# A change to a kernel

A Trainium2 kernel in raw Bass. Each change is traced through the code before it is run; then its result is given, and at the end why.

## The inputs

From the reference program:

~~~python
kernel_name = 'mk_recurrent_d1_jaxref_r8_4167d1'
~~~

The reference program's inputs, by name, type and shape:

~~~text
L0_attn_x: float32 [2, 1024, 128]
L0_attn_W_qkv: float32 [4, 128, 3072]
L0_attn_W_r: float32 [4, 128, 1024]
L0_attn_W_o: float32 [4, 1024, 128]
L0_attn_u: float32 [16, 64]
L0_attn_v: float32 [16, 64]
L0_attn_ln1_g: float32 [4, 128]
L0_attn_ln1_b: float32 [4, 128]
L0_attn_W_ff1: float32 [4, 128, 512]
L0_attn_b_ff1: float32 [4, 512]
L0_attn_W_ff2: float32 [4, 512, 128]
L0_attn_b_ff2: float32 [4, 128]
L0_attn_ln2_g: float32 [4, 128]
L0_attn_ln2_b: float32 [4, 128]
L0_ffn_w_router: float32 [8, 128]
L0_ffn_w_up: float32 [8, 512, 128]
L0_ffn_b_up: float32 [8, 512]
L0_ffn_w_down: float32 [8, 128, 512]
L0_ffn_b_down: float32 [8, 128]
~~~

## The kernel

This version passes the check below. Parts that the changes do not touch are left out, as marked.

~~~python
from contextlib import ExitStack
import concourse.bass as bass
from concourse import mybir
LAYERS, BATCH, SEQ, D, HEADS, DH, FF = 4, 2, 1024, 128, 16, 64, 512
EXPERTS, UP = 8, 512
PAIRS = HEADS // 2
KT = SEQ // 128
HALF = 512
TOK = BATCH * SEQ
MX_TILES = 32
PROJ = [("k", 0), ("k", 1), ("q", 0), ("q", 1)]
PROJ_AT = {6: 0, 8: 1, 11: 2, 13: 3}
MX_AT = ["", "", "", "bc", "abc", "ab", "abc", "ab", "abc", "ab", "abc", "ab", "abc", "ab", "abc", "ab"]
POOL_BOTH = (4, 6, 10, 12, 14)
DONE = 8 * (HEADS - 2)
RC_AT = 7
SPLIT_AT = 4
EXP0 = 64
TAIL_AT = 1
SUM_AT = 9
def build(nc, a, out_t):
    f32 = mybir.dt.float32
    f32r = mybir.dt.float32r
    ALU = mybir.AluOpType
    ACT = mybir.ActivationFunctionType
    AX = mybir.AxisListType.X
    SCALE = DH ** -0.5
    EPS = 1e-5
    ctx = ExitStack()
    with ctx:
        def sb(name, shape, dt=f32):
            return ctx.enter_context(nc.sbuf_tensor(name, shape, dt))
        def sem(name):
            return ctx.enter_context(nc.semaphore(name))
        xn_dram = nc.dram_tensor("xn_scratch", [BATCH + 1, D, SEQ], f32).ap()
        g_dram = nc.dram_tensor("gate_scratch", [BATCH, D, SEQ], f32).ap()
        route_dram = nc.dram_tensor("route_scratch", [EXPERTS, TOK], f32).ap()
        v_dram = nc.dram_tensor("v_scratch", [KT, 128, HEADS * DH], f32).ap()
        c_dram = nc.dram_tensor("c_scratch", [HEADS, 2, SEQ], f32).ap()
        rowsum_dram = nc.dram_tensor("rowsum_scratch", [PAIRS, 2, SEQ], f32).ap()
        ident = sb("ident", [128, 128])
        r_hi = sb("r_hi", [D, SEQ], f32r)
# ... lines 43 to 120 left out
        bank = [ctx.enter_context(nc.psum_tensor(f"bank{i}", [128, HALF], f32)) for i in range(4)]
        mxp = ctx.enter_context(nc.psum_tensor("mxp", [128, 2, HALF], f32))
        pv = ctx.enter_context(nc.psum_tensor("pv", [128, HALF], f32))
        pj = ctx.enter_context(nc.psum_tensor("pj", [128, HALF], f32))
# ... lines 125 to 151 left out
        wraw_in, w_split, proj = sem("w_raw_loaded"), sem("w_split"), sem("projected")
        hi_done, lo_done = sem("proj_hi_done"), sem("proj_lo_done")
        k2_rows, qm_rows, score_tiles = sem("k2_written"), sem("qm_written"), sem("score_tiles_written")
        v_in = [sem("v_slot_loaded0"), sem("v_slot_loaded1")]
        m_chain, split_chain = sem("m_chain"), sem("w_hi_done")
        mx_mm, mx_red, m_split = sem("max_tile"), sem("max_reduced"), sem("max_split")
        m_row = [sem("m_rows0"), sem("m_rows1")]
        st_done, exp_done, pv_done = sem("scores"), sem("exps"), sem("pv_step")
# ... lines 160 to 166 left out
        SEEDS = [(exp_done, EXP0 + 4), (pv_done, 2), (add_done[0], 2), (add_done[1], 2), (sum_cp, 1), (pv_ev, 1),
# ... lines 168 to 173 left out
        def _(sp):
# ... lines 175 to 189 left out
            def expert_weights(s, e):
                sp.dma_start(e_up[s], a["w_upT"][e]).then_inc(e_in[s], 16)
                sp.dma_start(e_dn[s], a["w_downT"][e].rearrange("(c p) d -> p c d", p=128)).then_inc(e_in[s], 16)
                sp.dma_start(bias_e[:, s, :], a["bias_e"][e]).then_inc(e_in[s], 16)
            def load_c_weights(l, wk, u, wr, v):
                sp.dma_start(wk, a["W_k"][l]).then_inc(cw_in, 16)
                sp.dma_start(u, a["u"].broadcast_to([128, SEQ])).then_inc(cw_in, 16)
                sp.dma_start(wr, a["W_r_next"][l]).then_inc(cw_in, 16)
                sp.dma_start(v, a["v"].broadcast_to([128, SEQ])).then_inc(cw_in, 16)
# ... lines 199 to 217 left out
            sp.dma_start(hT[:, :], xn_dram[0]).then_inc(h_in, 16)
            def load_w(m, l, p):
                sp.wait_ge(w_split, m + 1)
                sp.wait_ge(seeded, 1)
                sp.dma_start(w_raw[:, 0:2, :], a["W_qkv"][l, :, 0:2 * SEQ].rearrange(
                    "d (t a n) -> d t a n", t=2, n=128)[:, :, p, :]).then_inc(wraw_in, 16)
                sp.dma_start(w_raw[:, 2, :], a["W_r"][l].rearrange("d (a n) -> d a n", n=128)[:, p, :]).then_inc(wraw_in, 16)
            def raw(x):
                return x.bitcast(f32)
            def k2_tile(m, s, c_rows=None):
                sp.wait_ge(lo_done, 4 * m + 2)
                for h in range(2):
                    sp.dma_start(raw(k2[0:64, s, h, :]), raw(kq_hi[64 * h:64 * h + 64, 0, :])).then_inc(k2_rows, 16)
                    if c_rows:
                        c_rows(h)
            def qm_tile(m):
                sp.wait_ge(lo_done, 4 * m + 4)
                sp.wait_ge(mx_mm, 32 * m + 1)
                for h in range(2):
                    sp.dma_start(raw(qm[0:64, h, :]), raw(kq_hi[64 * h:64 * h + 64, 1, :])).then_inc(qm_rows, 16)
            def rest_tiles(s):
                for h in range(2):
                    hs = slice(64 * h, 64 * h + 64)
                    sp.dma_start(raw(k1[0:64, s, h, :]), raw(kq_hi[hs, 0, :])).then_inc(score_tiles, 16)
                    sp.dma_start(raw(k1[64:128, s, h, :]), raw(kq_lo[hs, 0, :])).then_inc(score_tiles, 16)
                    sp.dma_start(raw(q1[0:64, s, h, :]), raw(kq_hi[hs, 1, :])).then_inc(score_tiles, 16)
                    sp.dma_start(raw(q1[64:128, s, h, :]), raw(kq_hi[hs, 1, :])).then_inc(score_tiles, 16)
                    sp.dma_start(raw(q2[0:64, s, h, :]), raw(kq_lo[hs, 1, :])).then_inc(score_tiles, 16)
            def load_v(g, m, p, s):
                sp.dma_start(v_slot[:, s, :, :], v_dram.rearrange(
                    "t k (a n) -> k t a n", n=128)[:, :, p, :]).then_inc(v_in[s], 16)
            def m_rows(m, s, half):
                sp.wait_ge(m_split, 2 * m + half + 1)
                for h in range(2):
                    for i in range(2):
                        sp.dma_start(raw(q2[66 + i:67 + i, s, h, half * HALF:(half + 1) * HALF]),
                                     raw(m_hl[:, half, h, i, :])).then_inc(m_row[half], 16)
            def store_sums(n, p):
                sp.wait_ge(sum_cp, 2 * n + 3)
                sp.wait_ge(seeded, 1)
                for h in range(2):
                    sp.dma_start(rowsum_dram.rearrange("a h n -> h a n")[h, p, :], srow[64 * h:64 * h + 1, :]).then_inc(sum_out, 16)
            def unit(g, l, p, s, prev=True, proj2=True, nxt=True):
                n = g * PAIRS + p
                if nxt:
                    qm_tile(n + 1)
                if proj2:
                    load_w(n + 2, l, p + 2)
                if nxt:
                    sp.wait_ge(pv_done, 16 * n + 2)
                    rest_tiles(1 - s)
                    load_v(g, n + 1, p + 1, 1 - s)
                if prev:
                    store_sums(n - 1, p - 1)
                if nxt:
                    m_rows(n + 1, 1 - s, 0)
                if proj2:
                    sp.wait_ge(st_done, 32 * n + 33)
                    k2_tile(n + 2, s, c_from_dram(p + 2, s))
                if nxt:
                    m_rows(n + 1, 1 - s, 1)
            def c_from_dram(p, s):
                return lambda h: sp.dma_start(raw(k2[64:66, s, h, :]), c_dram[2 * p + h]).then_inc(k2_rows, 16)
            sp.wait_ge(down_done, 4 * EXPERTS + 2)
            for i in range(2):
                sp.dma_start(raw(k2[66:68, i, :, :]), raw(qm[64:66, :, :])).then_inc(ones_in, 16)
                sp.dma_start(raw(q2[64:66, i, :, :]), raw(qm[64:66, :, :])).then_inc(ones_in, 16)
            with sp.Fori(0, BATCH) as b:
                with sp.Fori(0, LAYERS) as l:
                    g = b * LAYERS + l
                    load_w(g * PAIRS, l, 0)
                    sp.wait_ge(f2_mm, 2 * g + 1)
                    sp.wait_ge(seeded, 1)
                    sp.dma_start(st_rT, a["rT"]).then_inc(layer_in, 16)
                    load_w(g * PAIRS + 1, l, 1)
                    sp.dma_start(st_wv, a["W_qkv"][l, :, 2 * SEQ:3 * SEQ]).then_inc(layer_in, 16)
                    sp.wait_ge(gfin, 1)
                    sp.wait_ge(seeded, 1)
                    sp.dma_start(w_o[:, :, :], a["W_o"][l].rearrange("(a p) d -> p a d", p=128)).then_inc(weights_in, 16)
                    sp.dma_start(w_f1[:, :], a["W_ff1"][l]).then_inc(weights_in, 16)
                    sp.dma_start(w_f2[:, :, :], a["W_ff2"][l].rearrange("(c p) d -> p c d", p=128)).then_inc(weights_in, 16)
                    sp.wait_ge(ln_out, 4 * g + 4)
                    sp.wait_ge(seeded, 1)
                    sp.dma_start(par[:, :], a["par"][l]).then_inc(weights_in, 16)
                    sp.wait_ge(ones_in, 64)
                    k2_tile(g * PAIRS, 0)
                    qm_tile(g * PAIRS)
                    sp.wait_ge(c_lo_done, 2 * g + 2)
                    sp.wait_ge(c_hi_done, 2 * g + 2)
                    for h in range(2):
                        sp.dma_start(raw(k2[64:66, 0, h, :]), raw(c_hl[h:h + 1, :, :])).then_inc(k2_rows, 16)
                    rest_tiles(0)
                    sp.dma_start(c_dram[:, 0, :], raw(c_hl[:, 0, :])).then_inc(c_out, 16)
                    sp.dma_start(c_dram[:, 1, :], raw(c_hl[:, 1, :])).then_inc(c_out, 16)
                    sp.wait_ge(c_out, 32 * g + 32)
                    sp.wait_ge(g_out, 16 * BATCH)
                    sp.wait_ge(res_out, 16 * b + 16)
                    m_rows(g * PAIRS, 0, 0)
                    for i in range(4):
                        sp.wait_ge(v_out[i], 32 * g + 32)
                    load_v(g, g * PAIRS, 0, 0)
                    k2_tile(g * PAIRS + 1, 1, c_from_dram(1, 1))
                    m_rows(g * PAIRS, 0, 1)
                    with sp.Fori(0, 1) as p:
                        unit(g, l, p, 0, prev=False)
                    with sp.Fori(0, 2) as j:
                        unit(g, l, j * 2 + 1, 1)
                        unit(g, l, j * 2 + 2, 0)
                    with sp.Fori(5, 6) as p:
                        unit(g, l, p, 1)
                    with sp.Fori(6, 7) as p:
                        unit(g, l, p, 0, proj2=False)
                    with sp.Fori(7, 8) as p:
                        unit(g, l, p, 1, proj2=False, nxt=False)
                    sp.wait_ge(sum_out, 32 * (g * PAIRS + 7) + 1)
                    sp.dma_start(rc[0:DONE, :], rowsum_dram.rearrange("a h (c n) -> (a h c) n", n=128)[0:DONE, :]).then_inc(rc_in, 16)
                    sp.wait_ge(rc_done, 2 * g + 1)
                    sp.dma_start(raw(rrow[0:HEADS - 2, :]), raw(rc_hi[0:DONE, :])).then_inc(rrow_in, 16)
                    sp.dma_start(raw(rrow[HEADS:2 * HEADS - 2, :]), raw(rc_lo[0:DONE, :])).then_inc(rrow_in, 16)
                    store_sums(g * PAIRS + 7, 7)
                    sp.wait_ge(sum_out, 32 * (g * PAIRS + 8) + 1)
                    sp.dma_start(rc[DONE:128, :], rowsum_dram.rearrange("a h (c n) -> (a h c) n", n=128)[DONE:128, :]).then_inc(rc_in, 16)
                    sp.wait_ge(rc_done, 2 * g + 2)
                    sp.dma_start(raw(rrow_last[0:2, :]), raw(rc_hi[DONE:128, :])).then_inc(rrow_last_in, 16)
                    sp.dma_start(raw(rrow_last[2:4, :]), raw(rc_lo[DONE:128, :])).then_inc(rrow_last_in, 16)
                    sp.wait_ge(op_done, 2 * g + 3)
                    sp.wait_ge(seeded, 1)
                    load_c_weights(l + 1, st_wk, st_u, st_wr, st_v)
                sp.wait_ge(f2_mm, 2 * b * LAYERS + 2 * LAYERS + 1)
                sp.wait_ge(seeded, 1)
                sp.dma_start(st_x, a["xT"].rearrange("d (b n) -> d b n", b=BATCH)[:, b, :]).then_inc(fin_in, 16)
# ... lines 349 to 358 left out
        def _(pe):
            def ln(H, half):
                for i in range(4):
                    t = half * 4 + i
                    last = nc.tensor.transpose(mxp[:, half, i * 128:(i + 1) * 128], xT[:, t * 128:(t + 1) * 128], ident[:, :])
                last.then_inc(ln_t, 1)
            def ln_back(H, half):
                pe.wait_ge(ln_y, H + 1)
                for i in range(4):
                    last = nc.tensor.transpose(mxp[:, half, i * 128:(i + 1) * 128], yT[:, half * 4 + i, :], ident[:, :])
                last.then_inc(ln_b, 1)
# ... lines 370 to 380 left out
            for t in range(16):
                last = nc.tensor.matmul(mxp[:, 0, t * EXPERTS:(t + 1) * EXPERTS], xn[:, t * 128:(t + 1) * 128],
                                        w_rt[:, :], start=True, stop=True)
            last.then_inc(lg_done, 1)
            pe.wait_ge(route_g, 1)
# ... lines 386 to 391 left out
            with pe.Fori(0, EXPERTS // 2) as ep:
                for s in range(2):
                    e = ep * 2 + s
                    def up(tc):
                        ts = slice(tc * HALF, (tc + 1) * HALF)
                        for f in range(4):
                            pe.wait_ge(gelu_done, (e * 4 + tc) * 4 + f + 1)
                            fs = slice(f * 128, (f + 1) * 128)
                            nc.tensor.matmul(bank[f][:, :], e_w[s][0][:, fs], xn_hi[:, ts], start=True, stop=False)
                            nc.tensor.matmul(bank[f][:, :], e_w[s][0][:, fs], xn_lo[:, ts], start=False, stop=False)
                            nc.tensor.matmul(bank[f][:, :], e_w[s][1][:, fs], xn_hi[:, ts], start=False, stop=True)\
                                .then_inc(up_done, 1)
                    def down(tc):
                        pe.wait_ge(mo_acc, e * 4 + tc + 7)
                        pe.wait_ge(glo_done, (e * 4 + tc) * 4 + 4)
                        hi, lo = e_hid[tc % 2]
                        for f in range(4):
                            fs = slice(HALF + f * 128, HALF + (f + 1) * 128)
                            nc.tensor.matmul(acc_bank[tc % 2][:, :], e_w[s][0][:, fs], hi[:, f, :], start=(f == 0), stop=False)
                            nc.tensor.matmul(acc_bank[tc % 2][:, :], e_w[s][0][:, fs], lo[:, f, :], start=False, stop=False)
                            last = nc.tensor.matmul(acc_bank[tc % 2][:, :], e_w[s][1][:, fs], hi[:, f, :],
                                                    start=False, stop=(f == 3))
                        last.then_inc(down_done, 1)
                    pe.wait_ge(ew_split, e * 2 + 2)
# ... lines 416 to 420 left out
            def project(m, i, after=(), dst=pj):
                kind, c = PROJ[i]
                if i in after:
                    pe.wait_ge(lo_done, 4 * m + i)
                cols = slice(c * HALF, (c + 1) * HALF)
                w = 1 if kind == "k" else 0
                ops = [(w_hi, w, h_hi), (w_hi, w, h_lo), (w_lo, w, h_hi)]
                if kind == "k":
                    ops += [(w_hi, 2, r_hi), (w_hi, 2, r_lo), (w_lo, 2, r_hi)]
                for j, (wt, k, x) in enumerate(ops):
                    last = nc.tensor.matmul(dst[:, :], wt[:, k, :], x[:, cols], start=(j == 0), stop=(j == len(ops) - 1))
                last.then_inc(proj, 1)
            def max_tile(m, s, t):
                if t == 0:
                    pe.wait_ge(k2_rows, 64 * m + 65)
                    pe.wait_ge(qm_rows, 32 * m + 33)
                half, h, j, c = t // 16, t // 8 % 2, t // 2 % 4, t % 2
                pe.wait_ge(mx_red, 32 * m + t + 1)
                w = qm[0:66, h, half * HALF:(half + 1) * HALF].rearrange("p (q j) -> p j q", j=4)[:, j, :]
                nc.tensor.matmul(mxp[:, c, :], w, k2[0:66, s, h, c * HALF:(c + 1) * HALF],
                                 start=True, stop=True).then_inc(mx_mm, 1)
            def scores(n, s, i):
                half, kt, h = i // 16, i // 2 % 8, i % 2
                if i % 16 == 0:
                    pe.wait_ge(m_row[half], 64 * n + 65)
                    pe.wait_ge(score_tiles, 160 * n + 161)
                pe.wait_ge(exp_done, EXP0 + 32 * n + i + 1)
                ks, qs = slice(kt * 128, (kt + 1) * 128), slice(half * HALF, (half + 1) * HALF)
                nc.tensor.matmul(bank[i % 4][:, :], k1[:, s, h, ks], q1[:, s, h, qs], start=True, stop=False)
                nc.tensor.matmul(bank[i % 4][:, :], k2[0:68, s, h, ks], q2[0:68, s, h, qs],
                                 start=False, stop=True).then_inc(st_done, 1)
            def sums(n, half):
                for h in range(2):
                    pe.wait_ge(add_done[h], 16 * n + 8 * half + 10)
                    last = nc.tensor.matmul(pj[64 * h:64 * h + 64, :], ones[:, :], acc[:, half, h, :], start=True, stop=True)
                last.then_inc(sum_mm, 1)
            def unit(g, p, s, prev=True, proj2=True, nxt=True):
                n = g * PAIRS + p
                t = 0
                for step in range(16):
                    half, kt = step // 8, step % 8
                    tiles = MX_AT[step] if nxt else ""
                    if proj2 and step in PROJ_AT:
                        i = PROJ_AT[step]
                        if i == 0:
                            pe.wait_ge(w_split, n + 4)
                            pe.wait_ge(sum_cp, 2 * n + 1)
                        if i == 2:
                            pe.wait_ge(sum_cp, 2 * n + 2)
                        project(n + 2, i, after=(1, 3))
                    if "a" in tiles:
                        max_tile(n + 1, 1 - s, t)
                        t += 1
                    if step < 15:
                        scores(n, s, 2 * step + 2)
                        scores(n, s, 2 * step + 3)
                    elif nxt:
                        scores(n + 1, 1 - s, 0)
                        scores(n + 1, 1 - s, 1)
                    if "b" in tiles:
                        max_tile(n + 1, 1 - s, t)
                        t += 1
                    if kt == 0:
                        pe.wait_ge(pv_ev, 2 * n + half + 1)
                    if step == 0:
                        pe.wait_ge(v_in[s], 8 * n - 8 * s + 16)
                    for h in range(2):
                        i = 2 * step + h
                        pe.wait_ge(exp_done, EXP0 + 32 * n + i + 5)
                        last = nc.tensor.matmul(pv[64 * h:64 * h + 64, :], v_slot[:, s, kt, 64 * h:64 * h + 64],
                                                probs[:, i % 4, :], start=(kt == 0), stop=(kt == 7))
                    last.then_inc(pv_done, 1)
                    if "c" in tiles:
                        max_tile(n + 1, 1 - s, t)
                        t += 1
                    if prev and step == TAIL_AT:
                        if nxt:
                            pe.wait_ge(lo_done, 4 * n + 8)
                        pe.wait_ge(sum_cp, 2 * n)
                        sums(n - 1, 1)
                    if step == SUM_AT:
                        if proj2:
                            pe.wait_ge(lo_done, 4 * n + 10)
                        pe.wait_ge(sum_cp, 2 * n + 1)
                        sums(n, 0)
            with pe.Fori(0, BATCH) as b:
                with pe.Fori(0, LAYERS) as l:
                    g = b * LAYERS + l
                    n0 = g * PAIRS
                    pe.wait_ge(ln_out, 4 * g + 4)
                    pe.wait_ge(w_split, n0 + 2)
                    for i in range(4):
                        if i < 2:
                            pe.wait_ge(hh_done, 2 * g + i + 1)
                            pe.wait_ge(hl_done, 2 * g + i + 1)
                        project(n0, i, dst=first_bank[i])
                    pe.wait_ge(layer_in, 32 * g + 32)
                    pe.wait_ge(wc_done, g + 1)
                    for half in range(2):
                        hs = slice(half * HALF, (half + 1) * HALF)
                        nc.tensor.matmul(bank[half][0:HEADS, :], wku[:, :], hT[:, hs], start=True, stop=False)
                        nc.tensor.matmul(bank[half][0:HEADS, :], wrv[:, :], st_rT[:, hs], start=False, stop=True)\
                            .then_inc(c_mm, 1)
                    pe.wait_ge(wv_split, g + 1)
                    t = 0
                    for i in range(16):
                        if i >= 4:
                            pe.wait_ge(v_ev, 16 * g + i - 3)
                        b_i = (i + 2) % 4
                        if i in (2, 3):
                            pe.wait_ge(c_lo_done, 2 * g + i - 1)
                        if i in (0, 1):
                            pe.wait_ge(lo_done, 4 * n0 + i + 3)
                        ks, cs = slice((i // 2) * 128, (i // 2 + 1) * 128), slice((i % 2) * HALF, (i % 2 + 1) * HALF)
                        nc.tensor.matmul(bank[b_i][:, :], h_hi[:, ks], wv_hi[:, cs], start=True, stop=False)
                        nc.tensor.matmul(bank[b_i][:, :], h_hi[:, ks], wv_lo[:, cs], start=False, stop=False)
                        nc.tensor.matmul(bank[b_i][:, :], h_lo[:, ks], wv_hi[:, cs], start=False, stop=True).then_inc(v_mm, 1)
                        if i >= 4:
                            for _ in range(2):
                                max_tile(n0, 0, t)
                                t += 1
                    pe.wait_ge(w_split, n0 + 3)
                    for i in range(4):
                        pe.wait_ge(lo_done, 4 * (n0 + 1) + max(i - 1, 0))
                        project(n0 + 1, i, dst=acc_bank[1 - i % 2])
                        for _ in range(2):
                            max_tile(n0, 0, t)
                            t += 1
                    pe.wait_ge(v_ev, 16 * g + 16)
                    pe.wait_ge(lo_done, 4 * (n0 + 1) + 4)
                    scores(n0, 0, 0)
                    scores(n0, 0, 1)
                    with pe.Fori(0, 1) as p:
                        unit(g, p, 0, prev=False)
                    with pe.Fori(0, 2) as j:
                        unit(g, j * 2 + 1, 1)
                        unit(g, j * 2 + 2, 0)
                    with pe.Fori(5, 6) as p:
                        unit(g, p, 1)
                    with pe.Fori(6, 7) as p:
                        unit(g, p, 0, proj2=False)
                    with pe.Fori(7, 8) as p:
                        unit(g, p, 1, proj2=False, nxt=False)
                    pe.wait_ge(sum_cp, 2 * (n0 + 7) + 2)
                    sums(n0 + 7, 1)
                    pe.wait_ge(rrow_in, 32 * g + 32)
                    pe.wait_ge(exp_done, EXP0 + 32 * (n0 + PAIRS) + 4)
                    for i in range(2 * PAIRS + 3):
                        if i < 2 * PAIRS:
                            if i >= 4:
                                pe.wait_ge(vec_norm, 2 * PAIRS * g + i - 3)
                            hs = slice((i % 2) * HALF, (i % 2 + 1) * HALF)
                            if i < 2 * PAIRS - 2:
                                nc.tensor.matmul(bank[i % 4][:, :], sel[:, i // 2, :], rrow[:, hs],
                                                 start=True, stop=True).then_inc(bc_mm, 1)
                            else:
                                if i == 2 * PAIRS - 2:
                                    pe.wait_ge(rrow_last_in, 32 * g + 32)
                                nc.tensor.matmul(bank[i % 4][:, :], sel_last[:, :], rrow_last[:, hs],
                                                 start=True, stop=True).then_inc(bc_mm, 1)
                        if i == 3:
                            pe.wait_ge(weights_in, 64 * g + 64)
                            pe.wait_ge(sum_cp, 2 * (n0 + PAIRS) + 1)
                            pe.wait_ge(pv_ev, 2 * (n0 + PAIRS) + 1)
                        if i >= 3:
                            o = i - 3
# ... lines 587 to 592 left out
                    H = 4 * g + 4
# ... lines 594 to 596 left out
                    def ff1(half):
                        pe.wait_ge(ln_out, H + half + 1)
                        for f in range(4):
                            if half:
                                pe.wait_ge(f1_act, 8 * g + f + 1)
                            nc.tensor.matmul(bank[f][:, :], w_f1[:, f * 128:(f + 1) * 128],
                                             hT[:, half * HALF:(half + 1) * HALF], start=True, stop=True).then_inc(f1_mm, 1)
                    def ff2(half):
                        pe.wait_ge(f1_act, 8 * g + 4 * half + 4)
                        hs = slice(half * HALF, (half + 1) * HALF)
                        for f in range(4):
                            last = nc.tensor.matmul(acc_bank[half][:, :], w_f2[:, f, :], hid[:, f, hs], start=(f == 0), stop=(f == 3))
                        last.then_inc(f2_mm, 1)
# ... lines 610 to 622 left out
        def _(act):
            def ln(H, half, out, scale=1.0, bias=0.0):
                act.wait_ge(ln_var, H + 1)
                nc.scalar.activation(rs_l[:, :], var4[:, :], ACT.Ln).then_inc(act_chain, 1)
                act.wait_ge(act_chain, H + 1)
                nc.scalar.activation(rs_y[:, :], rs_l[:, :], ACT.Exp, scale=-0.5).then_inc(ln_rs, 1)
            def ln_finish(H, half, out, scale=1.0, bias=0.0):
                act.wait_ge(ln_b, H + 1)
                nc.scalar.activation(out, mxp[:, half, :], ACT.Identity, scale=scale, bias=bias).then_inc(ln_out, 1)
# ... lines 632 to 662 left out
            def hi_half(m, i, src=pj):
                kq, c = i // 2, i % 2
                if i == 0:
                    act.wait_ge(k2_rows, 64 * m + 1)
                    act.wait_ge(qm_rows, 32 * m + 1)
                    act.wait_ge(score_tiles, 160 * m + 1)
                act.wait_ge(proj, 4 * m + i + 2)
                nc.scalar.activation(kq_hi[:, kq, c * HALF:(c + 1) * HALF], src[:, :], ACT.Copy).then_inc(hi_done, 1)
            def unit(g, p, prev=True, proj2=True):
                n = g * PAIRS + p
                for step in range(16):
                    act.wait_ge(pv_done, 16 * n + step + 1)
                    for h in range(2):
                        act.wait_ge(add_done[h], 16 * n + step + 1)
                        i = 2 * step + h
                        act.wait_ge(st_done, 32 * n + i + 2)
                        nc.scalar.activation(probs[:, i % 4, :], bank[i % 4][:, :], ACT.Exp, scale=SCALE).then_inc(exp_done, 1)
                    if prev and step == 0:
                        evacuate(n - 1, p - 1, 1)
                    if step == 8:
                        evacuate(n, p, 0)
                    if proj2 and step in PROJ_AT:
                        hi_half(n + 2, PROJ_AT[step])
                    if prev and step == TAIL_AT + 1:
                        sum_copy(n - 1, 1)
                    if step == SUM_AT + 1:
                        sum_copy(n, 0)
            def evacuate(n, p, half):
                act.wait_ge(pv_done, 16 * n + 8 * half + 10)
                nc.scalar.activation(big[:, bass.ds(p * SEQ + half * HALF, HALF)], pv[:, :], ACT.Copy).then_inc(pv_ev, 1)
            def sum_copy(n, half):
                act.wait_ge(sum_mm, 2 * n + half + 4)
                if half == 0:
                    act.wait_ge(sum_out, 32 * n + 1)
                nc.scalar.activation(srow[:, half * HALF:(half + 1) * HALF], pj[:, :], ACT.Copy).then_inc(sum_cp, 1)
# ... lines 698 to 701 left out
            with act.Fori(0, BATCH) as b:
                with act.Fori(0, LAYERS) as l:
                    g = b * LAYERS + l
                    n0 = g * PAIRS
                    act.wait_ge(h_in, b * 16 + 16)
                    act.wait_ge(ln_out, 4 * g + 4)
# ... lines 708 to 710 left out
                    for i in range(4):
                        hi_half(n0, i, first_bank[i])
                    for half in range(2):
                        act.wait_ge(c_mm, 2 * g + half + 1)
                        nc.scalar.activation(c_hl[:, 0, half * HALF:(half + 1) * HALF], bank[half][0:HEADS, :], ACT.Copy)\
                            .then_inc(c_hi_done, 1)
                    for i in range(16):
                        t, c = i // 2, i % 2
                        act.wait_ge(v_mm, 16 * g + i + 1)
                        if t >= 4 and c == 0:
                            act.wait_ge(v_out[t % 4], 32 * g + 16)
                        nc.scalar.activation(st_val[t % 4][:, c * HALF:(c + 1) * HALF], bank[(i + 2) % 4][:, :],
# ... lines 723 to 726 left out
                    for i in range(4):
                        hi_half(n0 + 1, i, acc_bank[1 - i % 2])
                    with act.Fori(0, 1) as p:
                        unit(g, p, prev=False)
                    with act.Fori(0, 4) as j:
                        unit(g, j + 1)
                    with act.Fori(5, 6) as p:
                        unit(g, p)
                    with act.Fori(6, 7) as p:
                        unit(g, p, proj2=False)
                    with act.Fori(7, 8) as p:
                        unit(g, p, proj2=False)
                    evacuate(n0 + 7, 7, 1)
                    sum_copy(n0 + 7, 1)
                    H = 4 * g + 4
                    act.wait_ge(weights_in, 64 * g + 64)
                    for half in range(2):
                        ln(H + half, half, None)
                    def relu(half):
                        hs = slice(half * HALF, (half + 1) * HALF)
                        for f in range(4):
                            act.wait_ge(f1_mm, 8 * g + 4 * half + f + 1)
                            nc.scalar.activation(hid[:, f, hs], bank[f][:, :], ACT.Relu, bias=par[:, 5 + f:6 + f])\
                                .then_inc(f1_act, 1)
                    def ff_out(half):
                        act.wait_ge(f2_mm, 2 * g + half + 2)
                        nc.scalar.activation(xT[:, half * HALF:(half + 1) * HALF], acc_bank[half][:, :], ACT.Identity,
                                             bias=par[:, 4:5]).then_inc(x2_done, 1)
# ... lines 755 to 765 left out
        def _(dve):
            def ln(H, half, chain):
                def link(ins, k):
                    ins.then_inc(dve_chain, 1)
                    dve.wait_ge(dve_chain, H * 6 + k)
# ... lines 771 to 805 left out
            def rlink(ins):
                rch[0] += 1
                ins.then_inc(wc_chain, 1)
                dve.wait_ge(wc_chain, rch[0])
# ... lines 810 to 829 left out
            def c_weights(g, base, wk, u, wr, v):
                dve.wait_ge(cw_in, 64 * g + 64)
                for i, (w, uv, o) in enumerate(((wk, u, wku), (wr, v, wrv))):
                    nc.vector.tensor_tensor(w, w, uv, ALU.mult).then_inc(wc_chain, 1)
                    dve.wait_ge(wc_chain, base + i + 1)
                    last = nc.vector.tensor_reduce(o[:, :], w.rearrange("p (h d) -> p h d", d=DH), AX, ALU.add)
                last.then_inc(wc_done, 1)
            c_weights(0, WC0, *c_first)
            RC = WC0 + 2
            def gelu_lo(s, u, tc):
                for f in range(4):
                    dve.wait_ge(ghi_done, u * 4 + f + 1)
                    nc.vector.tensor_tensor(e_hid[tc % 2][1][:, f, :], e_h[tc % 2][:, f, :],
                                            e_hid[tc % 2][0][:, f, :].bitcast(f32), ALU.subtract).then_inc(glo_done, 1)
            def add_expert(s, u, tc):
                ts = slice(tc * HALF, (tc + 1) * HALF)
                dve.wait_ge(down_done, u + 3)
                dve.wait_ge(mo_acc, u + 8)
                nc.vector.scalar_tensor_tensor(e_tmp, acc_bank[tc % 2][:, :], bias_e[:, s, 4:5], gate_b[s][:, ts],
                                               op0=ALU.add, op1=ALU.mult).then_inc(wc_chain, 1)
                dve.wait_ge(wc_chain, u + RC + 1)
                nc.vector.tensor_tensor(gacc[:, ts], gacc[:, ts], e_tmp, ALU.add).then_inc(mo_acc, 1)
            def expert(s, ep, e, first=False):
                dve.wait_ge(e_in[s], ep * 48 + 48)
                for tc in range(4):
                    gelu_lo(s, e * 4 + tc, tc)
                    if tc > 0:
                        if tc == 1:
                            dve.wait_ge(gate_in[s], ep * 16 + 16)
                        add_expert(s, e * 4 + tc - 1, tc - 1)
                    elif not first:
                        add_expert(1 - s, e * 4 - 1, 3)
# ... lines 862 to 869 left out
            def reciprocals(g, part, rows):
                dve.wait_ge(rc_in, 32 * g + 16 * part + 16)
                nc.vector.reciprocal(rcp[rows, :], rc[rows, :]).then_inc(rc_chain, 1)
                dve.wait_ge(rc_chain, 4 * g + 2 * part + 1)
                nc.vector.tensor_copy(rc_hi[rows, :], rcp[rows, :]).then_inc(rc_chain, 1)
                dve.wait_ge(rc_chain, 4 * g + 2 * part + 2)
                nc.vector.tensor_tensor(rc_lo[rows, :], rcp[rows, :], rc_hi[rows, :].bitcast(f32), ALU.subtract).then_inc(rc_done, 1)
            def lo_half(m, i, src=pj):
                kq, c = i // 2, i % 2
                cs = slice(c * HALF, (c + 1) * HALF)
                dve.wait_ge(hi_done, 4 * m + i + 1)
                nc.vector.tensor_tensor(kq_lo[:, kq, cs], src[:, :], kq_hi[:, kq, cs].bitcast(f32), ALU.subtract)\
                    .then_inc(lo_done, 1)
            def max_reduce(m, t):
                half, h, j, c = t // 16, t // 8 % 2, t // 2 % 4, t % 2
                dve.wait_ge(mx_mm, 32 * m + t + 2)
                nc.vector.reduce_max(mx[:, half, h, j, c:c + 1], mxp[:, c, :], AX).then_inc(mx_red, 1)
                if t % 16 == 15:
                    dve.wait_ge(mx_red, 32 * m + t + 3)
                    nc.vector.tensor_tensor(mx_all[:, half, :, :], mx[:, half, :, :, 0], mx[:, half, :, :, 1],
                                            ALU.max).then_inc(m_chain, 1)
                    dve.wait_ge(m_chain, 4 * m + 2 * half + 1)
                    dve.wait_ge(m_row[half], 64 * m + 1)
                    nc.vector.tensor_scalar(m_hl[:, half, :, 0, :], mx_all[:, half, :, :], -1.0, None, ALU.mult).then_inc(m_chain, 1)
                    dve.wait_ge(m_chain, 4 * m + 2 * half + 2)
                    nc.vector.scalar_tensor_tensor(m_hl[:, half, :, 1, :], mx_all[:, half, :, :], -1.0,
                                                   m_hl[:, half, :, 0, :].bitcast(f32), op0=ALU.mult,
                                                   op1=ALU.subtract).then_inc(m_split, 1)
            def unit(g, p, proj2=True, nxt=True):
                n = g * PAIRS + p
                t = 0
                for step in range(16):
                    half, kt = step // 8, step % 8
                    tiles = MX_AT[step] if nxt else ""
                    for _ in range(len(tiles) - ("c" in tiles)):
                        max_reduce(n + 1, t)
                        t += 1
                    pr, ac = probs[:, 2 * step % 4, :], acc[:, half, 0, :]
                    if step not in POOL_BOTH:
                        dve.wait_ge(exp_done, EXP0 + 32 * n + 2 * step + 5)
                    if kt == 0:
                        dve.wait_ge(sum_mm, 2 * n + half + 2)
                        nc.vector.tensor_copy(ac, pr).then_inc(add_done[0], 1)
                    elif step not in POOL_BOTH:
                        dve.wait_ge(add_done[0], 16 * n + step + 2)
                        nc.vector.tensor_tensor(ac, ac, pr, ALU.add).then_inc(add_done[0], 1)
                    if proj2 and step in PROJ_AT:
                        lo_half(n + 2, PROJ_AT[step])
                    if not nxt and step == RC_AT:
                        reciprocals(g, 0, slice(0, DONE))
                    if "c" in tiles:
                        max_reduce(n + 1, t)
                        t += 1
            with dve.Fori(0, BATCH) as b:
                with dve.Fori(0, LAYERS) as l:
                    g = b * LAYERS + l
                    n0 = g * PAIRS
                    for half in range(2):
                        hs = slice(half * HALF, (half + 1) * HALF)
                        dve.wait_ge(hh_done, 2 * g + half + 1)
                        nc.vector.tensor_tensor(h_lo[:, hs], hT[:, hs], h_hi[:, hs].bitcast(f32), ALU.subtract).then_inc(hl_done, 1)
                    for i in range(4):
                        lo_half(n0, i, first_bank[i])
                    for half in range(2):
                        dve.wait_ge(c_hi_done, 2 * g + half + 1)
                        hs = slice(half * HALF, (half + 1) * HALF)
                        nc.vector.tensor_tensor(c_hl[:, 1, hs], bank[half][0:HEADS, :], c_hl[:, 0, hs].bitcast(f32), ALU.subtract)\
                            .then_inc(c_lo_done, 1)
                    for t in range(24):
                        max_reduce(n0, t)
                    for i in range(4):
                        lo_half(n0 + 1, i, acc_bank[1 - i % 2])
                        max_reduce(n0, 24 + 2 * i)
                        max_reduce(n0, 25 + 2 * i)
                    with dve.Fori(0, 3) as j:
                        unit(g, j * 2)
                        unit(g, j * 2 + 1)
                    with dve.Fori(6, 7) as p:
                        unit(g, p, proj2=False)
                    with dve.Fori(7, 8) as p:
                        unit(g, p, proj2=False, nxt=False)
                    for i in range(2 * PAIRS):
                        if i == 2 * PAIRS - 6:
                            dve.wait_ge(rrow_in, 32 * g + 32)
                            reciprocals(g, 1, slice(96, 128))
                        if i == 2 * PAIRS - 2:
                            dve.wait_ge(pv_ev, 2 * (n0 + PAIRS) + 1)
                        v = vecT[:, i // 2, (i % 2) * HALF:(i % 2 + 1) * HALF]
                        dve.wait_ge(bc_mm, 2 * PAIRS * g + i + 1)
                        nc.vector.tensor_tensor(v, bank[i % 4][:, :], v, ALU.mult).then_inc(vec_norm, 1)
                    for half in range(2):
                        hs = slice(half * HALF, (half + 1) * HALF)
                        dve.wait_ge(op_done, 2 * g + half + 2)
                        nc.vector.tensor_tensor(xT[:, hs], acc_bank[half][:, :], hT[:, hs], ALU.add).then_inc(x1_done, 1)
                    for k in range(2):
                        for half in range(2):
                            ln(4 * g + 4 + 2 * k + half, half, None)
                        if k == 0:
                            c_weights(g + 1, RC + 4 * EXPERTS + 2 * g, st_wk, st_u, st_wr, st_v)
                dve.wait_ge(ln_out, 4 * b * LAYERS + 4 * LAYERS + 4)
                dve.wait_ge(fin_in, b * 32 + 32)
                nc.vector.tensor_tensor(st_out, hT[:, :], st_wv, ALU.mult).then_inc(fin_done, 1)
                dve.wait_ge(fin_done, 2 * b + 3)
                nc.vector.tensor_tensor(st_out, st_out, st_x, ALU.add).then_inc(fin_done, 1)
        @block.gpsimd
        def _(pool):
# ... lines 976 to 998 left out
            def split_w(m):
                pool.wait_ge(wraw_in, 32 * m + 32)
                pool.wait_ge(proj, 4 * m + 1)
                nc.gpsimd.tensor_tensor(w_hi[:, :, :], w_raw[:, :, :], zeros[:, 0:384].rearrange("p (a n) -> p a n", a=3),
                                        ALU.add).then_inc(split_chain, 1)
                pool.wait_ge(split_chain, m + 1)
                nc.gpsimd.tensor_tensor(w_lo[:, :, :], w_raw[:, :, :], w_hi[:, :, :].bitcast(f32), ALU.subtract)\
                    .then_inc(w_split, 1)
            def unit(g, p, split2):
                n = g * PAIRS + p
                for step in range(16):
                    half, kt = step // 8, step % 8
                    if step in POOL_BOTH:
                        pool.wait_ge(exp_done, EXP0 + 32 * n + 2 * step + 5)
                        pool.wait_ge(add_done[0], 16 * n + step + 2)
                        nc.gpsimd.tensor_tensor(acc[:, half, 0, :], acc[:, half, 0, :], probs[:, 2 * step % 4, :],
                                                ALU.add).then_inc(add_done[0], 1)
                    pool.wait_ge(exp_done, EXP0 + 32 * n + 2 * step + 6)
                    pr, ac = probs[:, (2 * step + 1) % 4, :], acc[:, half, 1, :]
                    if kt == 0:
                        pool.wait_ge(sum_mm, 2 * n + half + 2)
                        nc.gpsimd.tensor_tensor(ac, pr, zeros[:, :], ALU.add).then_inc(add_done[1], 1)
                    else:
                        pool.wait_ge(add_done[1], 16 * n + step + 2)
                        nc.gpsimd.tensor_tensor(ac, ac, pr, ALU.add).then_inc(add_done[1], 1)
                    if split2 and step == SPLIT_AT:
                        split_w(n + 2)
            with pool.Fori(0, BATCH) as b:
                with pool.Fori(0, LAYERS) as l:
# ... lines 1028 to 1037 left out
                    with pool.Fori(0, 3) as j:
                        unit(g, j * 2, True)
                        unit(g, j * 2 + 1, True)
                    with pool.Fori(6, 7) as p:
                        unit(g, p, False)
                    with pool.Fori(7, 8) as p:
                        unit(g, p, False)
def position_encoding(np):
    pos = np.arange(SEQ - 1, -1, -1, dtype=np.float32)
    freq = np.float32(1.0) / np.power(np.float32(10000.0), np.arange(0, D, 2, dtype=np.float32) / np.float32(D))
    ang = pos[:, None] * freq[None, :].astype(np.float32)
    return np.ascontiguousarray(np.concatenate([np.sin(ang), np.cos(ang)], axis=-1).T.astype(np.float32))
def kernel(**inputs):
# ... lines 1051 to 1060 left out
    sel_last = np.tile(np.repeat(np.eye(2, dtype=np.float32), 64, axis=1), (2, 1))
# ... lines 1062 to 1083 left out
    }
    nc = bacc.Bacc("TRN2", target_bir_lowering=False, num_devices=1)
    args = {k: nc.dram_tensor("in_" + k, v.shape, _mybir.dt.from_np(v.dtype), kind="ExternalInput").ap()
            for k, v in arrays.items()}
    out = nc.dram_tensor("out_T", (D, TOK), _mybir.dt.float32, kind="ExternalOutput").ap()
# ... lines 1089 to 1092 left out
~~~

## The check

Each version is built for the chip and then run in the instruction-level simulator with its race detector on. The run must end, and the outputs must be finite and agree with the reference within bounds. A version can fail by a data race, a semaphore race, a deadlock, NaN or inf, wrong values, a read of memory that it has not written, or a refusal by the build. The simulator fills memory that was never written with NaN and refuses most reads of bytes that still belong to an earlier tile. The race detector takes semaphore waits and drains, with what follows from them, as order. Queue order serves between TensorE's matmuls and transposes, except in the row-tile case below; on another engine it does not order a compute instruction's write after an earlier compute instruction's read, whatever the distance. It also counts as data races, when nothing orders them, two engines on one PSUM bank and 32-partition quadrant, reads included; two matmuls from different row tiles of one tiling mode into one bank and quadrant; and two Pool instructions in which different Q7 cores both read or both write the same 16 partitions, the cores being counted from each operand's start partition. A wait on an engine's compute instruction covers its earlier compute instructions. Most reads of SBUF or PSUM bytes last written under another tensor's name are refused, padding included.

## Change 1, to the kernel above

~~~diff
--- before.py
+++ after.py
@@ -11,6 +11,8 @@
 PROJ = [("k", 0), ("k", 1), ("q", 0), ("q", 1)]
 PROJ_AT = {6: 0, 8: 1, 11: 2, 13: 3}
 MX_AT = ["", "", "", "bc", "abc", "ab", "abc", "ab", "abc", "ab", "abc", "ab", "abc", "ab", "abc", "ab"]
+FIRST_MX_AT = ["abc", "abc", "abc", "abc", "abcc", "",
+               "abc", "abcc", "abc", "abc", "abcc", "abc", "abc", "abc", "abc", "abc"]
 POOL_BOTH = (4, 6, 10, 12, 14)
 DONE = 8 * (HEADS - 2)
 RC_AT = 7
@@ -261,11 +263,12 @@
                 n = g * PAIRS + p
                 if nxt:
                     qm_tile(n + 1)
-                if proj2:
+                if proj2 and prev:
                     load_w(n + 2, l, p + 2)
-                if nxt:
+                if nxt and prev:
                     sp.wait_ge(pv_done, 16 * n + 2)
                     rest_tiles(1 - s)
+                if nxt:
                     load_v(g, n + 1, p + 1, 1 - s)
                 if prev:
                     store_sums(n - 1, p - 1)
@@ -317,6 +320,9 @@
                         sp.wait_ge(v_out[i], 32 * g + 32)
                     load_v(g, g * PAIRS, 0, 0)
                     k2_tile(g * PAIRS + 1, 1, c_from_dram(1, 1))
+                    sp.wait_ge(lo_done, 4 * (g * PAIRS + 1) + 4)
+                    rest_tiles(1)
+                    load_w(g * PAIRS + 2, l, 2)
                     m_rows(g * PAIRS, 0, 1)
                     with sp.Fori(0, 1) as p:
                         unit(g, l, p, 0, prev=False)
@@ -456,10 +462,11 @@
                 last.then_inc(sum_mm, 1)
             def unit(g, p, s, prev=True, proj2=True, nxt=True):
                 n = g * PAIRS + p
-                t = 0
+                queue = iter([(n + 1, 1 - s, t) for t in range(MX_TILES)] if prev else
+                             [(n, s, t) for t in range(16, MX_TILES)] + [(n + 1, 1 - s, t) for t in range(MX_TILES)])
                 for step in range(16):
                     half, kt = step // 8, step % 8
-                    tiles = MX_AT[step] if nxt else ""
+                    tiles = (MX_AT[step] if prev else FIRST_MX_AT[step]) if nxt else ""
                     if proj2 and step in PROJ_AT:
                         i = PROJ_AT[step]
                         if i == 0:
@@ -469,8 +476,7 @@
                             pe.wait_ge(sum_cp, 2 * n + 2)
                         project(n + 2, i, after=(1, 3))
                     if "a" in tiles:
-                        max_tile(n + 1, 1 - s, t)
-                        t += 1
+                        max_tile(*next(queue))
                     if step < 15:
                         scores(n, s, 2 * step + 2)
                         scores(n, s, 2 * step + 3)
@@ -478,8 +484,7 @@
                         scores(n + 1, 1 - s, 0)
                         scores(n + 1, 1 - s, 1)
                     if "b" in tiles:
-                        max_tile(n + 1, 1 - s, t)
-                        t += 1
+                        max_tile(*next(queue))
                     if kt == 0:
                         pe.wait_ge(pv_ev, 2 * n + half + 1)
                     if step == 0:
@@ -490,9 +495,8 @@
                         last = nc.tensor.matmul(pv[64 * h:64 * h + 64, :], v_slot[:, s, kt, 64 * h:64 * h + 64],
                                                 probs[:, i % 4, :], start=(kt == 0), stop=(kt == 7))
                     last.then_inc(pv_done, 1)
-                    if "c" in tiles:
-                        max_tile(n + 1, 1 - s, t)
-                        t += 1
+                    for _ in range(tiles.count("c")):
+                        max_tile(*next(queue))
                     if prev and step == TAIL_AT:
                         if nxt:
                             pe.wait_ge(lo_done, 4 * n + 8)
@@ -535,7 +539,7 @@
                         nc.tensor.matmul(bank[b_i][:, :], h_hi[:, ks], wv_hi[:, cs], start=True, stop=False)
                         nc.tensor.matmul(bank[b_i][:, :], h_hi[:, ks], wv_lo[:, cs], start=False, stop=False)
                         nc.tensor.matmul(bank[b_i][:, :], h_lo[:, ks], wv_hi[:, cs], start=False, stop=True).then_inc(v_mm, 1)
-                        if i >= 4:
+                        if i >= 8:
                             for _ in range(2):
                                 max_tile(n0, 0, t)
                                 t += 1
@@ -543,9 +547,6 @@
                     for i in range(4):
                         pe.wait_ge(lo_done, 4 * (n0 + 1) + max(i - 1, 0))
                         project(n0 + 1, i, dst=acc_bank[1 - i % 2])
-                        for _ in range(2):
-                            max_tile(n0, 0, t)
-                            t += 1
                     pe.wait_ge(v_ev, 16 * g + 16)
                     pe.wait_ge(lo_done, 4 * (n0 + 1) + 4)
                     scores(n0, 0, 0)
@@ -895,15 +896,15 @@
                     nc.vector.scalar_tensor_tensor(m_hl[:, half, :, 1, :], mx_all[:, half, :, :], -1.0,
                                                    m_hl[:, half, :, 0, :].bitcast(f32), op0=ALU.mult,
                                                    op1=ALU.subtract).then_inc(m_split, 1)
-            def unit(g, p, proj2=True, nxt=True):
+            def unit(g, p, prev=True, proj2=True, nxt=True):
                 n = g * PAIRS + p
-                t = 0
+                queue = iter([(n + 1, t) for t in range(MX_TILES)] if prev else
+                             [(n, t) for t in range(16, MX_TILES)] + [(n + 1, t) for t in range(MX_TILES)])
                 for step in range(16):
                     half, kt = step // 8, step % 8
-                    tiles = MX_AT[step] if nxt else ""
-                    for _ in range(len(tiles) - ("c" in tiles)):
-                        max_reduce(n + 1, t)
-                        t += 1
+                    tiles = (MX_AT[step] if prev else FIRST_MX_AT[step]) if nxt else ""
+                    for _ in range(len(tiles) - tiles.count("c")):
+                        max_reduce(*next(queue))
                     pr, ac = probs[:, 2 * step % 4, :], acc[:, half, 0, :]
                     if step not in POOL_BOTH:
                         dve.wait_ge(exp_done, EXP0 + 32 * n + 2 * step + 5)
@@ -917,9 +918,8 @@
                         lo_half(n + 2, PROJ_AT[step])
                     if not nxt and step == RC_AT:
                         reciprocals(g, 0, slice(0, DONE))
-                    if "c" in tiles:
-                        max_reduce(n + 1, t)
-                        t += 1
+                    for _ in range(tiles.count("c")):
+                        max_reduce(*next(queue))
             with dve.Fori(0, BATCH) as b:
                 with dve.Fori(0, LAYERS) as l:
                     g = b * LAYERS + l
@@ -935,15 +935,14 @@
                         hs = slice(half * HALF, (half + 1) * HALF)
                         nc.vector.tensor_tensor(c_hl[:, 1, hs], bank[half][0:HEADS, :], c_hl[:, 0, hs].bitcast(f32), ALU.subtract)\
                             .then_inc(c_lo_done, 1)
-                    for t in range(24):
+                    for t in range(16):
                         max_reduce(n0, t)
                     for i in range(4):
                         lo_half(n0 + 1, i, acc_bank[1 - i % 2])
-                        max_reduce(n0, 24 + 2 * i)
-                        max_reduce(n0, 25 + 2 * i)
-                    with dve.Fori(0, 3) as j:
-                        unit(g, j * 2)
-                        unit(g, j * 2 + 1)
+                    with dve.Fori(0, 1) as p:
+                        unit(g, p, prev=False)
+                    with dve.Fori(1, 6) as p:
+                        unit(g, p)
                     with dve.Fori(6, 7) as p:
                         unit(g, p, proj2=False)
                     with dve.Fori(7, 8) as p:
~~~

### Trace

1. The hunks, in order.
 - `FIRST_MX_AT` is a new table of max-tile places for a group's first unit.
 - SP `unit`: with `prev=False`, `load_w(n + 2)`, the `pv_done` wait and `rest_tiles` are dropped. `load_v` stays (w_raw, k1, q1, q2, v_slot).
 - SP prologue: adds a wait on `lo_done`, then `rest_tiles(1)` and `load_w(n0 + 2)`, ahead of `m_rows(n0, 0, 1)`.
 - PE `unit`: tiles come from a queue, which in the first unit holds tiles 16..31 of n and then 32 of n+1 (mxp, mx_mm).
 - PE prologue: max tiles start at v step `i >= 8`, and none stand beside `project(n0 + 1, ...)`.
 - DVE `unit`: the same queue. DVE prologue: 16 reduces instead of 32. Loops become 0..1, 1..6, 6, 7.

2. Tile counts. `FIRST_MX_AT` has lengths 3,3,3,3,4,0,3,4,3,3,4,3,3,3,3,3. Running totals are 12 after step 3, 16 after step 4, 16 after step 5, 23 after step 7, 33 after step 10 and 48 after step 15. The queue holds 16 + 32 = 48. The v loop issues 2 tiles for each of i = 8..15, which is 16, and `for t in range(16)` reduces 16. `MX_AT` sums to 2 + 6·3 + 6·2 = 32. Every n therefore still gets 32 tiles in order, and the bases 32·m in `mx_mm` and `mx_red` hold.

3. Does DVE take tiles in PE's order? PE puts a, b, then the c's into a step. DVE takes `len(tiles) - tiles.count("c")` first, then the c's. For "abcc" this is 2 + 2 on both sides. `max_tile` waits on `mx_red, 32 * m + t + 1`, while `max_reduce` waits on `mx_mm, 32 * m + t + 2`. The seed lines are partly left out; the `qm_tile` wait 32m+1 and the t+3 wait after a reduce imply seeds of 1 and 2, so tile t needs tile t−2 reduced. In "abcc" the first c needs a and the second needs b, both reduced before DVE's add. No cycle arises within a step.

4. Are tiles 16..31 of n0 early enough? Scores i = 16 are issued at PE step 7 (2·7+2) and wait on `m_row[1], 64 * n + 65`. Tile 31 of n0 is the second c of step 4. DVE step 4 is in `POOL_BOTH`, so DVE has no add there. It reduces tile 31, does the split and raises `m_split` to 2n0+2. SP is standing at `m_rows(n0, 0, 1)` and sends the rows. Before that, PE steps 0..4 need only scores up to i = 11, which use half 0. This closes.

5. Is SP held there while something earlier needs it? Pool's `split_w(n + 2)` at step 4 needs `wraw_in, 32 * m + 32` for m = n0+2. That load is now issued ahead of the blocking `m_rows`. The hoisted `load_w` waits on `w_split, n0 + 3`, the same count that PE's `project(n0 + 1)` needs, so Pool's split of n0+1 precedes it. The Pool lines are left out, but PE's printed wait needs the same split in the prologue. The load also follows Pool's last reads of w_raw.

6. First tile of n0+1, PE step 6 "a". It waits on `qm_rows, 32 * m + 33` and `k2_rows, 64 * m + 65`. k2 rows for n0+1 are sent in SP's prologue. `qm_tile(n0 + 1)` is SP's next work after `m_rows(n0, 0, 1)`. It waits on `mx_mm, 32 * (n0 + 1) + 1`, all of n0's tiles, which are issued by step 4. The overwrite of qm follows its last reader. PE's empty step 5 leaves room, and no PE work of step 6 is required for that DMA.

7. ACT at step 6: `hi_half(n + 2, 0)` waits on `k2_rows`, `qm_rows` and `score_tiles` for all copies of n0+1. Score tiles come from the hoisted `rest_tiles(1)`, and qm from step 6 above. ACT's step 6 exps stand before it. DVE's `lo_half` at step 6 comes after a and b, and PE asks for it only at step 8 (`project` i = 1). This closes without a cycle.

8. Does `rest_tiles(1)` overwrite slot 1 of k1, q1, q2 while unit n0−1 still reads it? The old `pv_done` wait ordered this. The new line is `sp.wait_ge(lo_done, 4 * (g * PAIRS + 1) + 4)`. That `lo_half` waits on `hi_done`, which waits on `proj` for n0+1, a PE matmul after all of unit n0−1's scores. The stated rule lets a wait on an engine's instruction cover earlier ones, so the order holds. The same chain covers `load_v` into v_slot[1], which lost the `pv_done` wait but follows this one in SP's program.

9. Could `score_tiles` be met by the wrong DMAs? The Trainium skill's page on DMA warns that two in-flight transfers on one semaphore can fill each other's counts. Here `hi_half(n0 + 1, 0)` waits on `score_tiles, 160 * (n0 + 1) + 1`, which means `rest_tiles(0)` has wholly landed. `lo_done` for n0+1 follows it, so `rest_tiles(1)` starts only once the PE's threshold 160·n0+161 is already met. Sources kq_hi and kq_lo are complete at `lo_done` 4m+4, and their next writer waits for all 160 counts.

10. mx, mx_all and m_hl between the moved halves. `mx` is read under `m_chain` waits before later reduces rewrite it. `mx_all[half]` is rewritten for n0+1 after a wait on `mx_red` that covers reduces issued after the older `scalar_tensor_tensor`. `m_hl` is rewritten after `m_row[half], 64 * m + 1`. `m_chain` goes 4m+1..4m+4 in the unchanged tile order.

11. PSUM with the tiles removed from the projections: `project(n0 + 1, i)` keeps its `lo_done` waits 4m, 4m, 4m+1, 4m+2 for `acc_bank`. Scores still wait on `v_ev, 16 * g + 16`. Each mxp bank is one c, guarded by `mx_red`. The skill's PSUM page asks for guarding by bank and quadrant, which those counts do.

12. Rest of unit 0 and the last trip. Tile 15 of n0+1 is queue index 31, in step 10, so `m_rows(n0 + 1, 1, 0)` goes out before scores(n0+1, 0) at step 15. Tile 31 falls at the "c" of step 15, and its rows are needed at step 7 of the next unit. `k2_tile(n0 + 2, 0)` waits on `st_done, 32 * n + 33`, later than all max tiles of n0 that read k2[0]. Unit 1 on SP loads n0+3, so no `load_w` is lost or doubled. Unit 7 has `nxt=False`, so its tiles are empty. DVE's `unit` does not use s, so the loop 1..6 needs no parity.

13. Sums in unit 0: `sums(n, 0)` at step 9 needs `lo_done` 4n+10, from the `lo_half`s at steps 6 and 8. DVE reaches the second once PE has issued step 8 entire. `project` i = 2 at step 11 needs `sum_cp` from ACT step 10. Neither depends on a later max tile.

14. Forecast: no place traced leaves an access unordered or a wait unmet. The riskiest new access is `rest_tiles(1)` into slot 1, closed by the `lo_done` wait before it. The left-out seeds and Pool prologue leave some doubt; the version is expected to pass.

Verdict before the run: it passes the check (chance of passing: 90 in 100).

### Result

The version passed the check.

## Why change 1 passed

A near version deadlocked:

~~~text
DeadlockException: Deadlock detected!
simulate(): machine quiescent with 5 timeline(s) still parked — deadlock:
  Core 0: ACT waits for PE, PE waits for SP, SP waits for ACT.
  The program has branches, so an instruction said to be still to come may never run.
  Core 0: ACT is stuck at I-5333 (EventSemaphore, just before kernel.py:679): pv_step (Sem177) is 18 and must be >= 19. PE I-1680 (Matmult, kernel.py:494) adds 1 on each pass of its loop, and PE is stuck in that loop at I-2179; 95 more instructions would add to it.
[cut]
~~~

From that version to this one:

~~~diff
--- before.py
+++ after.py
@@ -269,4 +269,5 @@
                     sp.wait_ge(pv_done, 16 * n + 2)
                     rest_tiles(1 - s)
+                if nxt:
                     load_v(g, n + 1, p + 1, 1 - s)
                 if prev:
~~~

The easiest place to break is SP's first unit, where two gates were separated. `rest_tiles(1)` and `load_w(n0 + 2)` moved to the prologue, so unit 0 must skip them; the v load did not move, so unit 0 must keep it. The bare `if nxt:` above `load_v(g, n + 1, p + 1, 1 - s)` does this.

The near version left `load_v` under `if nxt and prev`, so nothing filled `v_slot[1]` for n0+1. The message names engines; the waits below are likely, read from the code for n0 = 0. PE's unit 1, step 0, waits on `pe.wait_ge(v_in[s], 8 * n - 8 * s + 16)`, that is 16 on `v_in[1]`, which only SP raises. `pv_step` is 18: a seed of 2 plus 16 steps. ACT needs 19 at step 2, before its `sum_copy(n - 1, 1)`. SP passes its own `pv_done` wait of 18, then `store_sums` waits on `sum_cp` for that copy. That closes the printed cycle.

Keeping the load is also ordered. In unit 0 it has no `pv_done` wait, but SP has already passed `sp.wait_ge(lo_done, 4 * (g * PAIRS + 1) + 4)`. This follows PE's projections for n0+1, issued after the old unit's last `v_slot[1]` reads. The check's rule that a wait on an engine's compute instruction covers its earlier compute instructions decides this.

The trace in hindsight. Step 8 did the most: it closed the reuse of k1, q1, q2 and `v_slot[1]` through the `lo_done` wait, and steps 2 to 4 closed the new tile order. No step of it fails. One link is thin: step 1 records that `load_v` stays, but no later step follows `v_in[1]` to PE's wait of 16 in unit 1, which is where the near version stopped. Step 14 put the most weight on `rest_tiles(1)` instead. Step 3's seeds and step 5's Pool prologue rested on left-out lines; the pass settles that doubt for the simulator. The chip was not run.

To carry over. When first-trip work is hoisted out of a loop body and gated off there, check each statement under the gate separately: what moved must be skipped, what did not move must stay, and every consumer's semaphore count must still be fed.
